# Attention with a memory read, plus mixture-of-experts and shared-expert feed-forward

A Trainium2 kernel in raw Bass, and a series of changes to it. Each change is traced through the code, then its result is given.

Five engine queues run in one `nc.Block()`, ordered only by hand-written semaphores. Queries and keys are split into three bf16 parts and stacked in DRAM; SP loads the stacks into `q_st` and `k_st`, and the 32 attention steps form scores with extra rows that subtract the row maximum. `att` is one buffer with several lives: shared-expert weights and products first, then stacks and probabilities, then the split expert weights, then the late shared-expert work. The 39 expert tiles run through `over_tiles`, which writes out tiles at both ends and loops over pairs between them, alternating two buffers by `a`. The late half of the shared expert splits its weights and activations into high and low parts that the tensor engine multiplies.

## The inputs

The reference program's inputs, by name, type and shape:

~~~text
L0_attn_x: float32 [4, 512, 256]
L0_attn_Wq: float32 [256, 256]
L0_attn_Wk: float32 [64, 256]
L0_attn_Wv: float32 [64, 256]
L0_attn_memory: float32 [64, 64]
L0_attn_memory_norm: float32 [64, 1]
L0_attn_memory_weight: float32 [1]
L0_ffn_router_w: float32 [256, 8]
L0_ffn_w1: float32 [8, 256, 1024]
L0_ffn_w2: float32 [8, 512, 256]
L0_ffn_w_gate: float32 [256, 1024]
L0_ffn_w_up: float32 [256, 1024]
L0_ffn_w_down: float32 [1024, 256]
~~~

## The kernel

This version passes the check below. Parts that the changes do not touch are left out, as marked.

~~~python
from contextlib import ExitStack
import numpy as np
import concourse.bass as bass
from concourse import mybir
F32 = mybir.dt.float32
BF16 = mybir.dt.bfloat16
F32R = mybir.dt.float32r
I32 = mybir.dt.int32
U32 = mybir.dt.uint32
ALU = mybir.AluOpType
ACT = mybir.ActivationFunctionType
X_AXIS = mybir.AxisListType.X
P = 128
def wait(eng, sem, value):
    if isinstance(value, int) and value <= 0:
        return
    eng.wait_ge(sem, value)
def build(nc, x, wqT, wkT, wvT, memory, memory_norm, memory_weight, router_w, w1, w2, w_gate, w_up, w_down, out):
    BATCH, SEQ, D = x.shape
    T = BATCH * SEQ
    NT = T // P
    KD = D // P
    DKV = wkT.shape[1]
    DH = 8
    H = DKV // DH
    G = D // DKV
    ST = SEQ // P
    STEPS = BATCH * H
    E, _, F2 = w1.shape
    F = F2 // 2
    FS = w_gate.shape[1]
    TOPK = 2
    TILES = (T * TOPK + E * (P - 1)) // P
    SLOTS = TILES * P
    SCALE = float(np.float32(1.0 / np.sqrt(np.float32(DH))))
    EPS = 1e-5
    Q_PART = (0, 0, 1, 1, 0, 2)
    K_PART = (0, 1, 0, 1, 2, 0)
    NC = len(Q_PART)
    R = NC * DH
    RM = R + 3
    HALF = 64
    PAIR = G // 2
    MEMW = DKV + 1
    assert (D, DKV, H, G, ST, E, F, FS, TILES) == (256, 64, 8, 4, 4, 8, 512, 1024, 39)
    q_stacks = nc.dram_tensor("q_stacks", [G, H, R, T], BF16, kind="Internal").ap()
    k_stacks = nc.dram_tensor("k_stacks", [H, R, T], BF16, kind="Internal").ap()
    slot_x = nc.dram_tensor("slot_x", [SLOTS, D], F32, kind="Internal").ap()
    slot_y = nc.dram_tensor("slot_y", [SLOTS, D], F32, kind="Internal").ap()
    x_rows = x.rearrange("b s d -> (b s) d")
    out_rows = out.rearrange("b s d -> (b s) d")
    with ExitStack() as ctx:
        def sb(name, shape, dt=F32):
            return ctx.enter_context(nc.sbuf_tensor(name, shape, dt))
        def sem(name):
            return ctx.enter_context(nc.semaphore(name))
        ps = ctx.enter_context(nc.psum_tensor("ps", [P, 8, 512], F32))
# ... lines 58 to 60 left out
        with nc.sbuf_tensor("split", [P, 24576], F32R) as split:
            pass
        big = sb("big", [P, 24576])
        with nc.sbuf_tensor("att_r", [P, 9216], F32R) as att_r:
            pass
        att = sb("att", [P, 9216])
        o_sb = sb("o_sb", [P, 2, 512])
        v_all = sb("v_all", [P, NT, DKV])
# ... lines 69 to 85 left out
        iota_e = sb("iota_e", [P, E])
        iota_t = sb("iota_t", [P, TILES])
        full_at = sb("full_at", [P, NT])
        onehot = sb("onehot", [P, TOPK * NT, E], BF16)
# ... lines 90 to 93 left out
        slot = sb("slot", [P, TOPK * NT], U32)
        expert_f = sb("expert_f", [P, TILES])
        expert = sb("expert", [P, TILES], I32)
        mden = sb("mden", [P, 2, 2, G])
        smax = sb("smax", [P, 2, 16])
# ... lines 99 to 107 left out
        gt = big[:, 23312:23440].rearrange("p (e c) -> p e c", e=E)
        le = big[:, 23440:23440 + TILES * E].rearrange("p (j e) -> p j e", e=E)
        qf = big[:, 0:4096].rearrange("p (m t) -> p m t", m=KD)
        qr = big[:, 4096:8192].rearrange("p (m t) -> p m t", m=KD)
        qc = [big[:, 8192 + 2048 * n:8192 + 2048 * (n + 1)].bitcast(BF16).rearrange("p (m t) -> p m t", m=KD)
              for n in range(3)]
        kv = big[:, 14336:16384]
        kf = kv[0:DKV, :]
        kr = big[0:DKV, 16384:18432]
        qe = big[:, 14336:18432].rearrange("p (m t) -> p m t", m=KD)
        kc = [big[0:DKV, 18432 + 1024 * n:18432 + 1024 * (n + 1)].bitcast(BF16) for n in range(3)]
        wq_sb = big[:, 21504:22016].rearrange("p (k n) -> p k n", k=KD)
        wkv_sb = big[:, 22016:22272].rearrange("p (k n) -> p k n", k=KD)
        mtmp = big[:, 4096:6144].rearrange("p (a d) -> p a d", a=8)
        w1_sb = big[:, 0:16384].rearrange("p (e k n) -> p e k n", e=E, k=KD)
        w2_sb = big[:, 16384:24576].rearrange("p (e k n) -> p e k n", e=E, k=F // P)
        probs = att[:, 0:4096].rearrange("p (a g s) -> p a g s", a=2, g=G)
        q_st = [att[:, c:c + 512].bitcast(BF16).rearrange("p (g s) -> p g s", g=PAIR)
                for c in (6144, 6656, 7168, 4096)]
        k_st = [att[:, c:c + 256].bitcast(BF16) for c in (8192, 8448, 8704, 4608)]
        wg_sb = att[:, 0:2048].rearrange("p (k n) -> p k n", k=KD)
        wu_sb = att[:, 2048:4096].rearrange("p (k n) -> p k n", k=KD)
        wd_sb = att[:, 4096:6144].rearrange("p (k n) -> p k n", k=FS // P)
        sh_silu = att[:, 6144:7168].rearrange("p (a n) -> p a n", a=2)
        late_silu = att[:, 0:1024].rearrange("p (a n) -> p a n", a=2)
        sh_h = att[:, 7168:8192].rearrange("p (a n) -> p a n", a=2)
        silu_buf = [sh_silu, xnT[:, :, 0:512]]
        h_buf = [sh_h, o_sb]
        wg_late = att[:, 6912:8960].rearrange("p (k n) -> p k n", k=KD)
        wu_late = xnT[:, :, 0:FS]
        wd_late = [v_all[:, 4 * f:4 * f + 4, :].rearrange("p c n -> p (c n)") for f in range(4)] + \
                  [o_sb[:, f // 2, D * (f % 2):D * (f % 2 + 1)] for f in range(4)]
        w_hi, w_lo = [[split[:, 1536 * f + 768 * n:1536 * f + 768 * (n + 1)] for f in range(FS // P)] for n in range(2)]
        x_hi, x_lo = [split[:, 12288 + 2048 * n:14336 + 2048 * n].rearrange("p (k n) -> p k n", k=KD) for n in range(2)]
        h_hi, h_lo = [[split[:, 16384 + 1536 * a + 512 * n:16896 + 1536 * a + 512 * n] for n in range(3)]
                      for a in range(2)]
        h_full = [att[:, 1024 + 512 * n:1536 + 512 * n] for n in range(3)]
        xnf = xn[:, :, :].rearrange("p c d -> p (c d)")
        e_xT0 = xnf[:, 0:256].rearrange("p (k n) -> p k n", k=KD)
        e_w_hi, e_w_lo = [[att_r[:, c:c + KD * F2].rearrange("p (k n) -> p k n", k=KD) for c in cs]
                          for cs in ((0, 4864), (2048, 6912))]
        e_x_hi, e_x_lo = [[att_r[:, c:c + D].rearrange("p (k n) -> p k n", k=KD) for c in cs]
# ... lines 150 to 205 left out
        max_done = sem("max_done")
        maxT_in_psum = sem("maxT_in_psum")
        negm_ready = sem("negm_ready")
        m_hi = sem("m_hi")
        m_res = sem("m_res")
        m_mid = sem("m_mid")
        m_ready = sem("m_ready")
        scores_ready = sem("scores_ready")
        probs_ready = sem("probs_ready")
        v_head_ready = sem("v_head_ready")
        pv_done = sem("pv_done")
        o_copied = sem("o_copied")
        oT_in_psum = sem("oT_in_psum")
        oT_copied = sem("oT_copied")
        rden_ready = sem("rden_ready")
        o_ready = sem("o_ready")
        o_added = sem("o_added")
        w12_loaded = sem("w12_loaded")
        ex_loaded = [sem(f"ex_loaded{n}") for n in range(2)]
        exT_in_psum = sem("exT_in_psum")
        exT_ready = sem("exT_ready")
        ex_lo_ready = sem("ex_lo_ready")
        ew_hi_ready = sem("ew_hi_ready")
        ew_hi_first = sem("ew_hi_first")
        ew_lo_ready = sem("ew_lo_ready")
        up_done = sem("up_done")
        silu_done = sem("silu_done")
        h_ready = sem("h_ready")
        hT_in_psum = sem("hT_in_psum")
        hT_ready = sem("hT_ready")
        y_in_psum = sem("y_in_psum")
        y_ready = sem("y_ready")
        y_stored = [sem(f"y_stored{n}") for n in range(2)]
        shw_loaded = sem("shw_loaded")
        gathered = [sem(f"gathered{a}") for a in range(2)]
        s_up = sem("s_up")
        s_silu = sem("s_silu")
        s_h = sem("s_h")
        s_hused = sem("s_hused")
# ... lines 245 to 249 left out
        x_lo_ready = sem("x_lo_ready")
        w_hi_ready = sem("w_hi_ready")
        w_lo_ready = sem("w_lo_ready")
        h_hi_ready = sem("h_hi_ready")
        h_lo_ready = sem("h_lo_ready")
        block = ctx.enter_context(nc.Block())
        NF = FS // P
        RING = (4, 5, 7)
        TURNS, MAX_AT, OUT_AT = 18, 4, 13
        def turn_of(u):
            return u + (u >= MAX_AT) + (u >= OUT_AT - 1)
        UNITS = ((0, 2), (2, 5), (5, 8), (8, 12))
        def live(j):
            return not isinstance(j, int) or 0 <= j < TILES
        def over_tiles(eng, tile):
            for j in range(4):
                tile(j, j // 2, j % 2)
            with eng.Fori(2, TILES // 2 - 1) as pair:
                for a in range(2):
                    tile(pair * 2 + a, pair, a)
            for j in range(TILES // 2 * 2 - 2, TILES + 2):
                tile(j, j // 2, j % 2)
        FIRST = 2 * NF
        LAST = 2 * NF
        HIDDEN = {2: range(0, 2), 3: range(2, 4), 4: range(4, 7), 5: range(7, 10), 6: range(10, 13), 7: range(13, 16)}
        NLOOP = STEPS // 4
        PAIRS = STEPS // 2
        @block.sync
        def _(sp):
            for n in range(4):
                sp.dma_start(acc[:, 4 * n:4 * n + 4, :],
                             x_rows[512 * n:512 * (n + 1), :].rearrange("(c p) d -> p c d", p=P))\
                  .then_inc(x_loaded[n], 16)
            sp.dma_start(wkv_sb[:, :, 0:DKV], wkT.rearrange("(k p) n -> p k n", p=P)).then_inc(proj_loaded, 16)
            sp.dma_start(wq_sb, wqT.rearrange("(k p) n -> p k n", p=P)).then_inc(proj_loaded, 16)
            sp.dma_start(wkv_sb[:, :, DKV:2 * DKV], wvT.rearrange("(k p) n -> p k n", p=P)).then_inc(proj_loaded, 16)
            sp.wait_ge(router_zero, 1)
            sp.dma_start(router[:, :, 0:E], router_w.rearrange("(k p) n -> p k n", p=P)).then_inc(proj_loaded, 16)
            sp.dma_start(wg_sb, w_gate.rearrange("(k p) n -> p k n", p=P)).then_inc(shw_loaded, 16)
            sp.dma_start(wu_sb, w_up.rearrange("(k p) n -> p k n", p=P)).then_inc(shw_loaded, 16)
            sp.dma_start(wd_sb, w_down.rearrange("(k p) n -> p k n", p=P)).then_inc(shw_loaded, 16)
            sp.dma_start(mixw[:, 0:1], memory_weight.partition_broadcast(P)).then_inc(small_loaded, 16)
            sp.wait_ge(mem_zero, 1)
            for a in range(2):
                sp.dma_start(mem_w[DKV * a:DKV * (a + 1), MEMW * a:MEMW * a + DKV], memory).then_inc(mem_loaded, 16)
                sp.dma_start(mem_w[DKV * a:DKV * (a + 1), MEMW * a + DKV:MEMW * (a + 1)], memory_norm)\
                  .then_inc(mem_loaded, 16)
            sp.wait_ge(consts_ready, 1)
            sp.dma_start(slot_x.rearrange("(j p) d -> p j d", p=P),
                         zeros[:, :].unsqueeze(1).to_broadcast([P, TILES, D])).then_inc(slots_cleared, 16)
            def ones_below(n):
                for half in range(2):
                    sp.dma_start(k_st[n][HALF * half + R:HALF * half + RM, :], ones[0:3, :]).then_inc(ones_rows, 16)
            for n in range(3):
                ones_below(n)
            for part, done in ((0, part_hi), (1, part_mid), (2, part_lo)):
                sp.wait_ge(done, 1)
                for c in range(NC):
                    if K_PART[c] == part:
                        sp.dma_start(k_stacks[:, DH * c:DH * (c + 1), :], kc[part][:, :]).then_inc(stacks_written, 16)
            for part, done in ((0, part_hi), (1, part_mid), (2, part_lo)):
                for m in range(KD):
                    sp.wait_ge(done, 2 + m)
                    for c in range(NC):
                        if Q_PART[c] == part:
                            sp.dma_start(q_stacks[2 * m:2 * m + 2, :, DH * c:DH * (c + 1), :], qc[part][:, m, :])\
                              .then_inc(stacks_written, 16)
            sp.wait_ge(stacks_written, 16 * NC * (1 + KD))
            def load_stack(b, h, n):
                for half in range(2):
                    rows = slice(HALF * half, HALF * half + R)
                    sp.dma_start(q_st[n][rows, :, :],
                                 q_stacks.rearrange("(g two) h r t -> two g h r t", two=2)[
                                     half, :, bass.ds(h, 1), :, bass.ds(b * SEQ, SEQ)].rearrange("g o r t -> r (o g) t"))\
                      .then_inc(stack_loaded[n], 16)
                    sp.dma_start(k_st[n][rows, :],
                                 k_stacks[bass.ds(h, 1), :, bass.ds(b * SEQ, SEQ)].rearrange("o r t -> r (o t)"))\
                      .then_inc(stack_loaded[n], 16)
            def m_rows(i, s):
                sp.wait_ge(m_ready, i + 1)
                for half in range(2):
                    for c in range(3):
                        row = HALF * half + R + c
                        sp.dma_start(q_st[s % 4][row:row + 1, :, :].rearrange("o g s -> o (g s)"),
                                     m_parts[8 * half:8 * half + 8, s % 2, c, :]).then_inc(m_loaded[s % 2], 16)
            sp.wait_ge(s_hused, NF)
            load_stack(0, 0, 0)
            load_stack(0, 1, 1)
            sp.wait_ge(s_hused, 2 * NF)
            ones_below(3)
            load_stack(0, 2, 2)
            def steps(b, h0, last):
                for s in range(4):
                    i = b * H + (h0 + s)
                    m_rows(i, s)
                    if last and s > 0:
                        continue
                    wait(sp, scores_ready, i * 16)
                    if h0 == 4 and s > 0:
                        load_stack(b + 1, s - 1, (s + 3) % 4)
                    else:
                        load_stack(b, h0 + s + 3, (s + 3) % 4)
            steps(0, 0, False)
            steps(0, 4, False)
            with sp.Fori(1, BATCH - 1) as b:
                steps(b, 0, False)
                steps(b, 4, False)
            steps(BATCH - 1, 0, False)
            def load_x(j, a):
                wait(sp, exT_in_psum, j - 1)
                sp.dma_start(e_x[:, a, :], slot_x[bass.ds(j * P, P), :]).then_inc(ex_loaded[a], 16)
# ... lines 361 to 364 left out
            def store_y(j, a):
                sp.wait_ge(y_ready, j + 1)
                sp.dma_start(slot_y[bass.ds(j * P, P), :], e_y[:, a, :]).then_inc(y_stored[a], 16)
            def tile(j, pair, a):
                if live(j + 2):
                    load_x(j + 2, a)
                if live(j - 2):
                    store_y(j - 2, a)
# ... lines 373 to 384 left out
        def _(pool):
            count = [0]
            def link(ins):
                count[0] += 1
                ins.then_inc(pool_step, 1)
                pool.wait_ge(pool_step, count[0])
# ... lines 391 to 401 left out
            pool.iota(iota_e[:, :], pattern=[[1, E]], base=0, channel_multiplier=0,
                      allow_small_or_imprecise_dtypes=True)
            pool.iota(iota_t[:, :], pattern=[[1, TILES]], base=0, channel_multiplier=0,
                      allow_small_or_imprecise_dtypes=True)
            pool.iota(full_at[:, :], pattern=[[P, NT]], base=0, channel_multiplier=0,
# ... lines 407 to 409 left out
            def scatter(first, count):
                for n in range(first, first + count):
                    pool.indirect_dma_start(
                        out=slot_x, out_offset=bass.IndirectOffsetOnAxis(ap=slot[:, n:n + 1], axis=0),
                        in_=xn[:, n % NT, :], in_offset=None).then_inc(scattered, 16)
            pool.wait_ge(v_copied, 2)
            def stage_v(i, b, h, s):
                wait(pool, pv_done, ST * (i - 1))
                first = (DH + 1) * (s % 2)
                pool.tensor_copy(v_head[:, s % 2, :, first:first + DH],
                                 v_all[:, bass.ds(b * ST, ST), bass.ds(h * DH, DH)]).then_inc(v_head_ready, 1)
# ... lines 421 to 450 left out
            SCATTERS = {1: (0, 5), 2: (5, 5), 3: (10, 5), 4: (15, 5), 5: (20, 4), 6: (24, 4), 7: (28, 4)}
            def steps(blk, b, h0, first=False):
                for s in range(4):
                    i = blk * 4 + s
                    if not (first and s == 0):
                        stage_v(i, b, h0 + s, s)
                        split_m(i, s, blk * 2 + s // 2)
                    if isinstance(i, int) and 1 <= i < 8:
                        scatter(*SCATTERS[i])
                    if s == 1 and not first:
                        add_o(blk * 2 - 1, 1, b if h0 == 4 else b - 1, (h0 - 2) % H)
                    if s == 3:
                        add_o(blk * 2, 0, b, h0)
            steps(0, 0, 0, first=True)
            steps(1, 0, 4)
            with pool.Fori(1, BATCH) as b:
                steps(b * 2, b, 0)
                steps(b * 2 + 1, b, 4)
            add_o(PAIRS - 1, 1, BATCH - 1, H - 2)
            for a in range(2):
                pool.wait_ge(y_stored[a], 16 * ((TILES + 1 - a) // 2))
            for n in range(NT // 4):
                wait(pool, s_mix, 8 * (n - 1))
# ... lines 474 to 480 left out
        def _(act):
            def sqrt_var(n):
                act.wait_ge(var_ready, n + 1)
                act.activation(sd[:, 4 * n:4 * n + 4], meanvar[:, 4 * n:4 * n + 4, 1], ACT.Sqrt).then_inc(sd_ready, 1)
            def copy_xT(n):
                act.wait_ge(xT_in_psum, n + 1)
                act.activation(xnT[:, n % 2, 512 * (n // 2):512 * (n // 2 + 1)], ps[:, n % 4, :], ACT.Copy)\
                   .then_inc(xT_copied, 1)
            def copy_qk(u):
                n, part = divmod(u, 3)
                act.wait_ge(qk_in_psum, u + 1)
                if part == 0:
                    ins = act.activation(kv[:, 512 * n:512 * (n + 1)], ps[:, 4 + u % 4, :], ACT.Copy)
                else:
                    ins = act.activation(qf[:, part - 1, 512 * n:512 * (n + 1)], ps[:, 4 + u % 4, :], ACT.Copy)
                ins.then_inc(qk_copied, 1)
# ... lines 497 to 517 left out
            def silu_shared(n, f):
                act.wait_ge(s_up, n * (2 * NF) + (2 * f + 1))
                wait(act, s_h, n * NF + max(f - 1, 0))
                act.activation(silu_buf[n][:, f % 2, :], ps[:, f % 2 * (1 - n), :], ACT.Silu).then_inc(s_silu, 1)
            def q_hi(m):
                act.activation(qc[0][:, m, :], qf[:, m, :], ACT.Copy).then_inc(part_hi, 1)
            def k_mid():
                act.wait_ge(residual, 1)
                act.activation(kc[1], kr, ACT.Copy).then_inc(part_mid, 1)
            def q_mid(m):
                act.wait_ge(residual, 2 + m)
                act.activation(qc[1][:, m, :], qr[:, m, :], ACT.Copy).then_inc(part_mid, 1)
            def q_tanh():
                act.wait_ge(q_elu_parts, 1)
                act.activation(qr, qr, ACT.Tanh, scale=0.5).then_inc(q_elu_parts, 1)
            def q_exp():
                act.wait_ge(q_min, 1)
                act.activation(qe, qr, ACT.Exp).then_inc(q_elu_parts, 1)
# ... lines 536 to 543 left out
            def negate_max(i, s):
                act.wait_ge(maxT_in_psum, i + 1)
                wait(act, m_ready, i - 1)
                act.activation(negm[:, s % 2, :], ps[0:16, RING[MAX_AT % 3], 0:P], ACT.Copy, scale=-1.0)\
                   .then_inc(negm_ready, 1)
            def evacuate_o(pair, a):
                act.wait_ge(pv_done, 2 * ST * (pair + 1))
                wait(act, oT_in_psum, pair - 1)
                act.activation(o_sb[:, a, :], ps[:, 6, :], ACT.Copy).then_inc(o_copied, 1)
            def copy_oT(pair, a):
                act.wait_ge(oT_in_psum, pair + 1)
                wait(act, o_ready, pair - 1)
                act.activation(oT_sb[:, a, :, :].rearrange("p (w two) n -> p w (two n)", two=2),
                               ps[:, RING[OUT_AT % 3], :].rearrange("p (w n) -> p w n", n=32)[:, :, 0:2 * (DH + 1)],
                               ACT.Copy).then_inc(oT_copied, 1)
            def copy_ex(j, a):
                act.wait_ge(exT_in_psum, j + 1)
                wait(act, up_done, (j - 1) * 2)
                place = e_xT0 if isinstance(j, int) and j == 0 else e_x_hi[a]
                act.activation(place, ps[:, 2, 0:D].rearrange("p (k n) -> p k n", k=KD), ACT.Copy)\
                   .then_inc(exT_ready, 1)
            def round_w1(j, a):
                e = act.value_load(expert[0:1, bass.ds(j, 1)], min_val=0, max_val=E - 1)
                wait(act, up_done, (j - 1) * 2)
                for k in range(KD):
                    act.activation(e_w_hi[a][:, k, :], w1_sb[:, bass.ds(e, 1), k, :].rearrange("p o n -> p (o n)"),
                                   ACT.Copy).then_inc(ew_hi_ready, 1)
            def exps(blk, s, first=False, last=False):
                i = blk * 4 + s
# ... lines 573 to 589 left out
            def load_expert(n):
                act.dma_start(w1_sb[:, n, :, :], w1[n].rearrange("(k p) n -> p k n", p=P)).then_inc(w12_loaded, 16)
                act.dma_start(w2_sb[:, n, :, :], w2[n].rearrange("(k p) n -> p k n", p=P)).then_inc(w12_loaded, 16)
            LATE = {-4: (4, 5), -3: (6,), -2: (7,), -1: ()}
            negate_max(0, 0)
            for i in range(4):
# ... lines 596 to 599 left out
                load_expert(i)
            with act.Fori(1, NLOOP - 1) as blk:
                for s in range(4):
                    exps(blk, s)
# ... lines 604 to 610 left out
            def load_shared():
                act.wait_ge(pv_done, ST * STEPS)
                act.dma_start(wu_late, w_up.rearrange("(k p) n -> p k n", p=P)).then_inc(shw_loaded, 16)
                act.dma_start(v_all[:, :, :].rearrange("p (f c) n -> p f (c n)", f=4),
                              w_down[0:4 * P, :].rearrange("(f p) n -> p f n", p=P)).then_inc(shw_loaded, 16)
                act.dma_start(o_sb[:, :, :].rearrange("p a (f n) -> p (a f) n", n=D),
                              w_down[4 * P:8 * P, :].rearrange("(f p) n -> p f n", p=P)).then_inc(shw_loaded, 16)
            def load_gate():
                act.wait_ge(up_done, 2 * (TILES - 1))
                act.dma_start(wg_late, w_gate.rearrange("(k p) n -> p k n", p=P)).then_inc(shw_loaded, 16)
            def split_x(n):
                act.activation(x_hi[:, :, 512 * n:512 * (n + 1)], xnT[:, :, 512 * (n + 2):512 * (n + 3)], ACT.Copy)\
                   .then_inc(x_hi_ready, 1)
            def split_w(f):
                act.activation(w_hi[f][:, 0:256].rearrange("p (k n) -> p k n", k=KD),
                               wg_late[:, :, P * f:P * (f + 1)], ACT.Copy)
                act.activation(w_hi[f][:, 256:512].rearrange("p (k n) -> p k n", k=KD),
                               wu_late[:, :, P * f:P * (f + 1)], ACT.Copy)
                act.activation(w_hi[f][:, 512:768], wd_late[f], ACT.Copy).then_inc(w_hi_ready, 1)
            def silu_g(j, a):
                act.wait_ge(up_done, j * 2 + 1)
                wait(act, h_ready, j - 1)
                act.activation(e_silu[:, a, :], ps[:, 4 * a, :], ACT.Silu).then_inc(silu_done, 1)
            def copy_y(j, pair, a):
                act.wait_ge(y_in_psum, j + 1)
                wait(act, y_stored[a], pair * 16)
                act.activation(e_y[:, a, :], ps[:, 6 + a, 0:D], ACT.Copy).then_inc(y_ready, 1)
            def tile(j, pair, a):
                if live(j + 1) and not (isinstance(j, int) and j == 0):
                    round_w1(j + 1, 1 - a)
                if live(j):
                    silu_g(j, a)
                if isinstance(j, int) and j == TILES - 1:
                    load_gate()
                if live(j + 1) and not (isinstance(j, int) and j == 0):
                    copy_ex(j + 1, 1 - a)
                if isinstance(j, int) and j == TILES + 1:
                    act.wait_ge(y_in_psum, TILES)
                    act.wait_ge(shw_loaded, 112)
                    split_x(0)
                    split_w(0)
                if live(j - 2):
                    copy_y(j - 2, pair - 1, a)
                if isinstance(j, int) and j == 3:
                    load_shared()
            over_tiles(act, tile)
            split_w(1)
            for m in range(LAST):
                act.wait_ge(s_up, 2 * (FIRST + m) + 1)
                act.wait_ge(s_h, FIRST + max(m - 1, 0))
                act.activation(late_silu[:, m % 2, :], ps[:, m % 2, :], ACT.Silu).then_inc(s_silu, 1)
                if m == 2:
                    split_x(1)
                if m + 2 < NF:
                    split_w(m + 2)
                act.wait_ge(s_h, FIRST + m + 1)
                wait(act, s_hused, FIRST + m - 2 if m > 2 else 0)
                act.activation(h_hi[m % 3], h_full[m % 3], ACT.Copy).then_inc(h_hi_ready, 1)
        @block.vector
        def _(dve):
            count = [0]
            def link(ins):
                count[0] += 1
                ins.then_inc(dve_step, 1)
                dve.wait_ge(dve_step, count[0])
            for n in range(4):
# ... lines 677 to 709 left out
            W = TOPK * NT
# ... lines 711 to 714 left out
            def res(n, f, r, c):
                dve.wait_ge(part_hi, n)
                dve.tensor_tensor(r, f, c, ALU.subtract).then_inc(residual, 1)
            def low(n, r, c, out_part):
                dve.wait_ge(part_mid, n)
                dve.wait_ge(residual, n)
                dve.tensor_tensor(out_part, r, c, ALU.subtract).then_inc(part_lo, 1)
            def elu_min():
                dve.wait_ge(part_lo, 3)
                dve.tensor_scalar_min(qr, qf, 0.0).then_inc(q_min, 1)
            def elu_mult(m):
                dve.wait_ge(q_elu_parts, 2)
                link(dve.scalar_tensor_tensor(qr[:, m, :], qe[:, m, :], 1.0, qr[:, m, :], ALU.add, ALU.mult))
            def elu_add(m):
                dve.scalar_tensor_tensor(qf[:, m, :], qf[:, m, :], 0.0, qr[:, m, :], ALU.max, ALU.add)\
                   .then_inc(sigma_ready, 1)
            def copy_ranks():
                dve.wait_ge(ranks_in_psum, 1)
                dve.tensor_copy(rank[:, :, :].rearrange("p w e -> p (w e)"), ps[:, 3, 0:W * E])
                ins = dve.tensor_copy(total[:, :, :].rearrange("p w e -> p (w e)"), ps[:, 3, W * E:2 * W * E])
                ins.then_inc(ranks_copied, 1)
                dve.wait_ge(ranks_copied, 1)
# ... lines 737 to 747 left out
            def count_tiles():
# ... lines 749 to 758 left out
                assert csrc is expert_sum
                link(dve.tensor_tensor(le, expert_sum[:, :].unsqueeze(1).to_broadcast([P, TILES, E]),
                                       iota_t[:, :].unsqueeze(2).to_broadcast([P, TILES, E]), ALU.is_le))
                link(dve.tensor_reduce(expert_f[:, :], le, X_AXIS, ALU.add))
                dve.tensor_scalar_min(expert[:, :], expert_f[:, :], float(E - 1)).then_inc(experts_known, 1)
# ... lines 764 to 781 left out
            def shared_h(n, f):
                dve.wait_ge(s_silu, n * NF + (f + 1))
                dve.wait_ge(s_up, n * (2 * NF) + (2 * f + 2))
                wait(dve, s_hused, n * NF + max(f - 1, 0))
                dve.tensor_tensor(h_buf[n][:, f % 2, :], silu_buf[n][:, f % 2, :],
                                  ps[:, 1 if n == 1 else 2 + f % 2, :], ALU.mult).then_inc(s_h, 1)
            def row_of(c):
                return acc[:, bass.ds(c, 1), :].rearrange("p o d -> p (o d)")
            def add_shared(n):
                dve.wait_ge(s_hused, n * NF + NF)
                for c in range(4):
                    row = row_of(n * 4 + c)
                    dve.tensor_tensor(row, row, ps[:, 4 + c, 0:D], ALU.add).then_inc(s_add, 1)
            def maxima(i, s, v, bank):
                dve.wait_ge(a_ready, i * 8 + (v + 1))
                if v == 0:
                    wait(dve, maxT_in_psum, i - 1)
                dve.reduce_max(smax[:, s % 2, :].rearrange("p (half v) -> p half v", half=2)[:, :, v],
                               ps[:, bank:bank + 2, :], X_AXIS).then_inc(max_done, 1)
# ... lines 801 to 815 left out
            for n in range(2):
                for f in range(NF):
                    tiles = HIDDEN.get(f, ()) if n == 1 else ()
                    for v in tiles[:2]:
                        maxima(v // 8, v // 8, v % 8, 2)
# ... lines 821 to 830 left out
            for n in range(NT // 2):
                dve.wait_ge(mem_in_psum, n + 1)
                read = ps[:, 2 * (n % 2):2 * (n % 2) + 2, 0:G * MEMW].rearrange("p a (g n) -> p a g n", g=G)
                link(dve.reciprocal(mden[:, n % 2, :, :], read[:, :, :, DKV]))
                wait(dve, mem_added, n - 3)
                for a in range(2):
                    last = dve.scalar_tensor_tensor(
                        mtmp[:, 2 * (n % 4) + a, :].rearrange("p (g n) -> p g n", g=G), read[:, a, :, 0:DKV],
                        mixw[:, 2:3], mden[:, n % 2, a, :].unsqueeze(2).to_broadcast([P, G, DKV]),
                        ALU.mult, ALU.mult)
                last.then_inc(mem_used, 1)
            def rest_w1(j, a, k):
                e = dve.value_load(expert[0:1, bass.ds(j, 1)], min_val=0, max_val=E - 1)
                w = w1_sb[:, bass.ds(e, 1), k, :].rearrange("p o n -> p (o n)")
                if isinstance(j, int) and j == 1:
                    dve.tensor_copy(e_w_hi[a][:, k, :], w).then_inc(ew_hi_first, 1)
                    dve.wait_ge(ew_hi_first, k + 1)
                else:
                    dve.wait_ge(ew_hi_ready, (j - 2) * 2 + (k + 1))
                dve.tensor_tensor(e_w_lo[a][:, k, :], w, e_w_hi[a][:, k, :], ALU.subtract).then_inc(ew_lo_ready, 1)
            def rest_x(j, a):
                dve.wait_ge(exT_ready, j + 1)
                dve.tensor_tensor(e_x_lo[a], ps[:, 2, 0:D].rearrange("p (k n) -> p k n", k=KD), e_x_hi[a],
                                  ALU.subtract).then_inc(ex_lo_ready, 1)
            def finish_o(pair, a):
                dve.wait_ge(oT_copied, pair + 1)
                wait(dve, o_added, pair - 1)
                o = oT_sb[:, a, :, :]
                dve.reciprocal(rden[:, a, :], o[:, :, DH]).then_inc(rden_ready, 1)
                dve.wait_ge(rden_ready, pair + 1)
                dve.scalar_tensor_tensor(otmp[:, a, :, :], o[:, :, 0:DH], mixw[:, 3:4],
                                         rden[:, a, :].unsqueeze(2).to_broadcast([P, 32, DH]), ALU.mult, ALU.mult)\
                   .then_inc(o_ready, 1)
            def step(blk, s, first=False, ahead=True):
# ... lines 865 to 870 left out
            for i in range(4):
                step(0, i, first=i == 0)
            with dve.Fori(1, NLOOP - 1) as blk:
                for s in range(4):
                    step(blk, s)
# ... lines 876 to 884 left out
            def copy_hT(j, a):
                dve.wait_ge(hT_in_psum, j + 1)
                wait(dve, y_in_psum, j - 1)
                dve.tensor_copy(e_hT[:, a, :, :].rearrange("p k n -> p (k n)"), ps[:, 3, :]).then_inc(hT_ready, 1)
            def make_h(j, a):
                dve.wait_ge(silu_done, j + 1)
                dve.wait_ge(up_done, j * 2 + 2)
                wait(dve, hT_in_psum, j - 1)
                dve.tensor_tensor(e_h[:, a, :], e_silu[:, a, :], ps[:, 4 * a + 1, :], ALU.mult).then_inc(h_ready, 1)
            def tile(j, pair, a):
                ahead = live(j + 1) and not (isinstance(j, int) and j == 0)
                if ahead:
                    for k in range(KD):
                        rest_w1(j + 1, 1 - a, k)
                if live(j):
                    make_h(j, a)
                if ahead:
                    rest_x(j + 1, 1 - a)
                if live(j - 1):
                    copy_hT(j - 1, 1 - a)
            def low_x(n):
                dve.wait_ge(x_hi_ready, n + 1)
                dve.tensor_tensor(x_lo[:, :, 512 * n:512 * (n + 1)], xnT[:, :, 512 * (n + 2):512 * (n + 3)],
                                  x_hi[:, :, 512 * n:512 * (n + 1)], ALU.subtract).then_inc(x_lo_ready, 1)
# ... lines 909 to 929 left out
            MIXES = {3: (0, 0), 4: (0, 1), 5: (1, 0), 6: (1, 1), 10: (2, 0), 11: (2, 1), 12: (3, 0), 13: (3, 1)}
# ... lines 931 to 933 left out
            for m in range(LAST):
                dve.wait_ge(s_silu, FIRST + m + 1)
                dve.wait_ge(s_up, 2 * (FIRST + m) + 2)
                wait(dve, s_hused, FIRST + m - 2 if m > 2 else 0)
                dve.tensor_tensor(h_full[m % 3], late_silu[:, m % 2, :], ps[:, 2 + m % 2, :], ALU.mult).then_inc(s_h, 1)
                if m == 2:
                    low_x(1)
# ... lines 941 to 951 left out
        def _(pe):
# ... lines 953 to 964 left out
            def project_qk(u):
# ... lines 966 to 968 left out
                for k in range(KD):
                    tokens = xnT[:, k, 512 * n:512 * (n + 1)]
                    if part == 0:
                        last = pe.matmul(ps[:, 4 + u % 4, :], wkv_sb[:, k, :], tokens,
                                         start=k == 0, stop=k == KD - 1)
                    else:
                        last = pe.matmul(ps[:, 4 + u % 4, :], wq_sb[:, k, P * (part - 1):P * part], tokens,
                                         start=k == 0, stop=k == KD - 1)
# ... lines 977 to 1014 left out
            def hidden_max(tiles, n):
                if n < len(tiles):
                    v = tiles[n]
                    pe.wait_ge(ranks_copied, 1)
                    scores_for_max(v // 8, v // 8, 0, v % 8, hidden=True)
            def scores_for_max(i, s, blk, v, hidden=False):
                if v == 0:
                    pe.wait_ge(stack_loaded[s], blk * 64 + 64)
                if hidden:
                    bank = 2
                    wait(pe, max_done, i * 8 + v)
                else:
                    bank = 2 * (v % 2)
                    if isinstance(i, int) and i == 2 and v < 2:
# ... lines 1029 to 1031 left out
                for half in range(2):
                    rows = slice(HALF * half, HALF * half + R)
                    last = pe.matmul(ps[:, bank + half, :], q_st[s][rows, g, P * st:P * (st + 1)], k_st[s][rows, :],
                                     start=True, stop=True)
                last.then_inc(a_ready, 1)
            def shared_group(n):
                for f in range(NF):
                    tiles = HIDDEN.get(f, ()) if n == 1 else ()
                    if n == 0:
                        wait(pe, s_h, max(f - 1, 0))
                        banks = f % 2, 2 + f % 2
                    else:
                        pe.wait_ge(s_h, n * NF + f)
                        banks = 0, 1
# ... lines 1046 to 1049 left out
                    elif n > 0:
                        shared_down(n - 1, NF - 1)
            pe.wait_ge(shw_loaded, 48)
            pe.wait_ge(v_copied, 2)
            pe.wait_ge(logits_copied, 1)
# ... lines 1055 to 1058 left out
            W = TOPK * NT
# ... lines 1060 to 1064 left out
            def bank_free(i, turn, outputs=0):
# ... lines 1066 to 1070 left out
                elif back == OUT_AT:
                    wait(pe, oT_copied, outputs)
                else:
                    v = back - (back > MAX_AT) - (back > OUT_AT)
                    wait(pe, probs_ready, i * 16 + (v + 1))
            def transpose_max(i, s):
                pe.wait_ge(max_done, i * 8 + 8)
                bank_free(i - 1, MAX_AT)
                pe.transpose(ps[0:16, RING[MAX_AT % 3], 0:P], smax[:, s % 2, :], ident[:, :])\
                  .then_inc(maxT_in_psum, 1)
# ... lines 1081 to 1097 left out
            def transpose_o(pair, a):
                pe.wait_ge(o_copied, pair + 1)
                if isinstance(pair, int) and pair == PAIRS - 1:
                    pe.wait_ge(probs_ready, STEPS * 16)
                else:
                    bank_free(pair * 2 + 2, OUT_AT)
                for st in range(ST):
# ... lines 1105 to 1117 left out
            def transpose_x(j, pair, a):
                pe.wait_ge(ex_loaded[a], pair * 16 + 16)
                if isinstance(j, int) and j == 1:
                    pe.wait_ge(exT_ready, 1)
                else:
                    wait(pe, ex_lo_ready, j - 1)
                for k in range(KD):
# ... lines 1125 to 1133 left out
            def up(j, a):
# ... lines 1135 to 1137 left out
                for n in range(2):
                    for count, (xs, ws) in enumerate(((e_x_hi, e_w_hi), (e_x_lo, e_w_hi), (e_x_hi, e_w_lo))):
                        for k in range(KD):
                            last = pe.matmul(ps[:, 4 * a + n, :], xs[a][:, k, :], ws[a][:, k, F * n:F * (n + 1)],
                                             start=count == 0 and k == 0, stop=count == 2 and k == KD - 1)
                    last.then_inc(up_done, 1)
            def step(blk, s, first=False, ahead=True, last=False):
# ... lines 1145 to 1147 left out
                for t in range(ST):
                    for g in range(PAIR):
                        v = PAIR * t + g
                        for half in range(2):
                            if not (last and turn_of(2 * v + half) - 3 == MAX_AT):
                                bank_free(i, turn_of(2 * v + half), pair if s % 2 == 0 else 0)
                        for half in range(2):
                            rows = slice(HALF * half, HALF * half + RM)
                            pe.matmul(ps[:, RING[turn_of(2 * v + half) % 3], :], k_st[s][rows, P * t:P * (t + 1)],
                                      q_st[s][rows, g, :], start=True, stop=True).then_inc(scores_ready, 1)
                        if ahead:
# ... lines 1159 to 1175 left out
            for i in range(4):
                step(0, i, first=i == 0)
            with pe.Fori(1, NLOOP - 1) as blk:
                for s in range(4):
                    step(blk, s)
# ... lines 1181 to 1197 left out
            def tile(j, pair, a):
                if live(j) and not (isinstance(j, int) and j == 0):
                    up(j, a)
                if live(j - 1):
                    transpose_h(j - 1, 1 - a)
                if live(j + 1) and not (isinstance(j, int) and j == 0):
                    transpose_x(j + 1, pair + a, 1 - a)
                if live(j - 2):
                    down(j - 2, a)
# ... lines 1207 to 1210 left out
            def split_up(m):
                n, f = m // NF, m % NF
                tokens = slice(512 * n, 512 * (n + 1))
                wait(pe, s_h, FIRST + m - 1 if m > 1 else 0)
                for w in range(2):
                    for count, (weights, xs, w_sem, x_sem) in enumerate((
# ... lines 1217 to 1225 left out
            def split_down(m):
                f = m % NF
                pe.wait_ge(h_lo_ready, m + 1)
                if m == 0:
                    pe.wait_ge(y_ready, TILES)
                if f == 0:
                    pe.wait_ge(s_add, 4 * (2 + m // NF))
# ... lines 1233 to 1245 left out
def kernel(L0_attn_x, L0_attn_Wq, L0_attn_Wk, L0_attn_Wv, L0_attn_memory, L0_attn_memory_norm, L0_attn_memory_weight,
           L0_ffn_router_w, L0_ffn_w1, L0_ffn_w2, L0_ffn_w_gate, L0_ffn_w_up, L0_ffn_w_down):
    import concourse.bacc as bacc
    from concourse.bass_utils import run_bass_kernel_spmd
    arrays = {
# ... lines 1251 to 1257 left out
    args = [nc.dram_tensor(name, a.shape, mybir.dt.from_np(a.dtype), kind="ExternalInput").ap()
            for name, a in arrays.items()]
    out = nc.dram_tensor("out", arrays["x"].shape, F32, kind="ExternalOutput").ap()
# ... lines 1261 to 1264 left out
~~~

## The check

Each version is built for the chip and then run in the instruction-level simulator with its race detector on. The run must end, and the outputs must be finite and agree with the reference within bounds. A version can fail by a data race (a PSUM bank conflict among them), a semaphore race, a deadlock, NaN or inf, wrong values, a read of memory that it has not written, or a refusal by the build. The simulator fills memory that was never written with NaN and refuses most reads of bytes that still belong to an earlier tile.

## Change 1, to the kernel above

~~~diff
--- before.py
+++ after.py
@@ -226,7 +226,6 @@
         exT_ready = sem("exT_ready")
         ex_lo_ready = sem("ex_lo_ready")
         ew_hi_ready = sem("ew_hi_ready")
-        ew_hi_first = sem("ew_hi_first")
         ew_lo_ready = sem("ew_lo_ready")
         up_done = sem("up_done")
         silu_done = sem("silu_done")
@@ -843,10 +842,8 @@
                 e = dve.value_load(expert[0:1, bass.ds(j, 1)], min_val=0, max_val=E - 1)
                 w = w1_sb[:, bass.ds(e, 1), k, :].rearrange("p o n -> p (o n)")
                 if isinstance(j, int) and j == 1:
-                    dve.tensor_copy(e_w_hi[a][:, k, :], w).then_inc(ew_hi_first, 1)
-                    dve.wait_ge(ew_hi_first, k + 1)
-                else:
-                    dve.wait_ge(ew_hi_ready, (j - 2) * 2 + (k + 1))
+                    dve.tensor_copy(e_w_hi[a][:, k, :], w).then_inc(ew_hi_ready, 1)
+                dve.wait_ge(ew_hi_ready, (j - 1) * 2 + (k + 1))
                 dve.tensor_tensor(e_w_lo[a][:, k, :], w, e_w_hi[a][:, k, :], ALU.subtract).then_inc(ew_lo_ready, 1)
             def rest_x(j, a):
                 dve.wait_ge(exT_ready, j + 1)
~~~

The semaphore `ew_hi_first` is removed, so the vector engine's copies for tile 1 now raise `ew_hi_ready`, and `rest_w1` always waits for `(j - 1) * 2 + (k + 1)`. Two things are to be checked: whether increments from `round_w1` for tile 2 can never stand in for the vector engine's own in the tile 1 waits, and whether each later threshold matches the combined count of both engines.

For tile 1, `rest_w1` issues `dve.tensor_copy(e_w_hi[a][:, k, :], w)`, which now raises `ew_hi_ready`, and then waits for 1 at `k = 0` and for 2 at `k = 1`. The other producer is `round_w1`, which the scalar engine's `tile` first calls at `j = 1`, for tile 2, raising the same semaphore once per `k`. Its guard there is `wait(act, up_done, (j - 1) * 2)`, a wait for 2. `make_h` waits for `j * 2 + 2`, so those two counts belong to tile 0. The guard covers neither tile 1's copies nor their waits.

The later thresholds add up: the vector engine gives 2, each tile from 2 on gives 2, and tile 2 waits for 3 and 4.

The total does not say who raised it, however. With tile 0's products done and the first copy still running, the scalar engine's increment can meet the wait for 1. The subtraction may then read `e_w_hi[1][:, 0, :]` before the copy has written it; the Trainium skill's VectorE page says queue order does not protect such a read.

Verdict: it fails with a semaphore race.

Result: the version failed with a semaphore race.

~~~text
SemaphoreRace: Activation (I-2032) increments semaphore 180:ew_hi_ready from 2 to 3 and is not ordered after DVE (I-3119)'s wait for it >= 1, which can be met by DVE (I-3111) (incremented it to 1) and also by this update: on hardware the wait may pass after either.
~~~

## Change 2, to the kernel above

~~~diff
--- before.py
+++ after.py
@@ -218,6 +218,7 @@
         oT_in_psum = sem("oT_in_psum")
         oT_copied = sem("oT_copied")
         rden_ready = sem("rden_ready")
+        rden_scaled = sem("rden_scaled")
         o_ready = sem("o_ready")
         o_added = sem("o_added")
         w12_loaded = sem("w12_loaded")
@@ -262,9 +263,9 @@
         def live(j):
             return not isinstance(j, int) or 0 <= j < TILES
         def over_tiles(eng, tile):
-            for j in range(4):
+            for j in range(6):
                 tile(j, j // 2, j % 2)
-            with eng.Fori(2, TILES // 2 - 1) as pair:
+            with eng.Fori(3, TILES // 2 - 1) as pair:
                 for a in range(2):
                     tile(pair * 2 + a, pair, a)
             for j in range(TILES // 2 * 2 - 2, TILES + 2):
~~~

The change declares a semaphore `rden_scaled` and lets `over_tiles` write out six tiles before its loop, which now starts at pair 3. Two things are to be checked: whether every engine still runs each tile exactly once, in order and with the same `pair` and `a`, and whether `rden_scaled`, which the diff neither raises nor waits on, leaves all other semaphores' counts and the semaphore budget intact.

`TILES` is 39, so the loop ends before pair 18 and the tail runs `j` from 36 to 40. The kernel wrote out 0 to 3 and looped pairs 2 to 17, tiles 4 to 35. Now 0 to 5 are written out and pairs 3 to 17 give tiles 6 to 35. For tiles 4 and 5, `j // 2` is 2 and `j % 2` is 0 and 1, the values the loop passed. As integers they meet tests such as `j == 0`, `j == 1`, `j == 3` and `j == TILES - 1`, but the calls pass only tiles 2 to 7 to helpers that test 0 or 1, and 4 and 5 match none. `live` is true for 2 to 7. The printed thresholds stay positive, as in `copy_y(2, 1, 0)` waiting for 16, so `wait` drops none. Each tile runs once with the same waits.

`sem` enters one `nc.semaphore` per name, and each wait goes through its own handle. The printed code names fewer than 100 semaphores; the Trainium skill's architecture overview gives 256 per core. An unused handle moves no count.

Verdict: it passes the check.

Result: the version passed the check.

## Change 3, to the kernel above

~~~diff
--- before.py
+++ after.py
@@ -124,7 +124,7 @@
         probs = att[:, 0:4096].rearrange("p (a g s) -> p a g s", a=2, g=G)
         q_st = [att[:, c:c + 512].bitcast(BF16).rearrange("p (g s) -> p g s", g=PAIR)
                 for c in (6144, 6656, 7168, 4096)]
-        k_st = [att[:, c:c + 256].bitcast(BF16) for c in (8192, 8448, 8704, 4608)]
+        k_st = [att[:, c:c + 256].bitcast(BF16) for c in (7680, 7936, 8192, 4608)]
         wg_sb = att[:, 0:2048].rearrange("p (k n) -> p k n", k=KD)
         wu_sb = att[:, 2048:4096].rearrange("p (k n) -> p k n", k=KD)
         wd_sb = att[:, 4096:6144].rearrange("p (k n) -> p k n", k=FS // P)
@@ -226,7 +226,6 @@
         exT_ready = sem("exT_ready")
         ex_lo_ready = sem("ex_lo_ready")
         ew_hi_ready = sem("ew_hi_ready")
-        ew_hi_first = sem("ew_hi_first")
         ew_lo_ready = sem("ew_lo_ready")
         up_done = sem("up_done")
         silu_done = sem("silu_done")
@@ -297,11 +296,9 @@
             sp.wait_ge(consts_ready, 1)
             sp.dma_start(slot_x.rearrange("(j p) d -> p j d", p=P),
                          zeros[:, :].unsqueeze(1).to_broadcast([P, TILES, D])).then_inc(slots_cleared, 16)
-            def ones_below(n):
+            for n in range(4):
                 for half in range(2):
                     sp.dma_start(k_st[n][HALF * half + R:HALF * half + RM, :], ones[0:3, :]).then_inc(ones_rows, 16)
-            for n in range(3):
-                ones_below(n)
             for part, done in ((0, part_hi), (1, part_mid), (2, part_lo)):
                 sp.wait_ge(done, 1)
                 for c in range(NC):
@@ -336,7 +333,6 @@
             load_stack(0, 0, 0)
             load_stack(0, 1, 1)
             sp.wait_ge(s_hused, 2 * NF)
-            ones_below(3)
             load_stack(0, 2, 2)
             def steps(b, h0, last):
                 for s in range(4):
@@ -843,10 +839,8 @@
                 e = dve.value_load(expert[0:1, bass.ds(j, 1)], min_val=0, max_val=E - 1)
                 w = w1_sb[:, bass.ds(e, 1), k, :].rearrange("p o n -> p (o n)")
                 if isinstance(j, int) and j == 1:
-                    dve.tensor_copy(e_w_hi[a][:, k, :], w).then_inc(ew_hi_first, 1)
-                    dve.wait_ge(ew_hi_first, k + 1)
-                else:
-                    dve.wait_ge(ew_hi_ready, (j - 2) * 2 + (k + 1))
+                    dve.tensor_copy(e_w_hi[a][:, k, :], w).then_inc(ew_hi_ready, 1)
+                dve.wait_ge(ew_hi_ready, (j - 1) * 2 + (k + 1))
                 dve.tensor_tensor(e_w_lo[a][:, k, :], w, e_w_hi[a][:, k, :], ALU.subtract).then_inc(ew_lo_ready, 1)
             def rest_x(j, a):
                 dve.wait_ge(exT_ready, j + 1)
~~~

The change moves three `k_st` buffers down in `att`, writes all four buffers' ones rows early, and replaces `ew_hi_first` with `ew_hi_ready`. Two things are to be checked: whether the early ones rows share no bytes with `wd_sb` or `sh_h` while those are in use, and whether the tile 1 waits in `rest_w1` can be met only by the vector engine's own copies.

`wd_sb` is columns 4096 to 6143 of `att`, 256 per `k`; `k_st[3]` is 4608 to 4863, exactly `wd_sb[:, 2, :]`. SP issues the `wd_sb` load, which raises `shw_loaded`, and then, after waits on `mem_zero` and `consts_ready`, the ones rows for `n = 3`. SP does not wait on `shw_loaded` between the two. The Trainium skill's DMA page states that sharing a queue does not order two DMAs' writes; only the completion semaphore does.

The two writes therefore race on partitions 48 to 50 and 112 to 114. Ones last corrupts `w_down`; weights last erases the ones. `sh_h` is a second fault: its upper half, 7680 to 8191, is the new `k_st[0]` and `k_st[1]`, and `shared_h` overwrites it at `f = 1`. That store needs `s_up` from products made after `shw_loaded` reaches 48, so it comes after the `wd_sb` load has landed and later in the run, though no wait orders it after the ones rows.

At the second place, `round_w1` for tile 2 raises `ew_hi_ready` after only `up_done` 2, tile 0's count, so it can meet tile 1's waits. That lies later still, among the expert tiles.

Verdict: it fails with a data race.

Result: the version failed with a data race.

~~~text
RaceCondition: Single-core race (core 0)
WRITE(att) without proper synchronization with prior op WRITE(att) that updates shw_loaded to 48, but this WRITE only waited on shw_loaded >= 0. Both are SDMA packets (numbered per (queue, engine) ring, over the whole run, in the order their producers registered them): prior is packets on HWDGE queue of SP (qSPDynamicHW) engines 0,1,2,3,4,5,6,7,8,9,10,11,12,13,14,15 (#10 on engine 0); current is packets on HWDGE queue of SP (qSPDynamicHW) engines 0,1,2 (#23 on engine 0): the two DMAs spray these bytes over their engines differently (or the simulator does not know which engine moves which byte  [cut]
[cut]
~~~

## Change 4, to the kernel above

~~~diff
--- before.py
+++ after.py
@@ -646,7 +646,7 @@
                     copy_ex(j + 1, 1 - a)
                 if isinstance(j, int) and j == TILES + 1:
                     act.wait_ge(y_in_psum, TILES)
-                    act.wait_ge(shw_loaded, 112)
+                    act.wait_ge(shw_loaded, 96)
                     split_x(0)
                     split_w(0)
                 if live(j - 2):
@@ -658,7 +658,7 @@
             for m in range(LAST):
                 act.wait_ge(s_up, 2 * (FIRST + m) + 1)
                 act.wait_ge(s_h, FIRST + max(m - 1, 0))
-                act.activation(late_silu[:, m % 2, :], ps[:, m % 2, :], ACT.Silu).then_inc(s_silu, 1)
+                act.activation(sh_silu[:, m % 2, :], ps[:, m % 2, :], ACT.Silu).then_inc(s_silu, 1)
                 if m == 2:
                     split_x(1)
                 if m + 2 < NF:
~~~

The scalar engine's wait before `split_x(0)` drops from 112 to 96 on `shw_loaded`, and the late Silu writes `sh_silu` instead of `late_silu`. Two things are to be checked: whether a count of 96 guarantees that `wg_late` has landed before `split_w(0)` reads it, and whether `sh_silu` is what the product into `h_full` reads and is clear of `wg_late` while `split_w` needs it.

`shw_loaded` rises by 16 per DMA: SP's `wg_sb`, `wu_sb` and `wd_sb` make 48, the three in `load_shared` make 96, and `load_gate`, the only load of `wg_late`, makes 112. `load_gate` is issued at `j == TILES - 1` and the wait stands at `j == TILES + 1`, with the gate DMA possibly in flight. The first six DMAs alone reach 96. So can a mix in which the gate's engine increments replace some from `load_shared`; the Trainium skill's DMA page warns of this when DMAs share a semaphore. The count of 96 does not say which of the last four transfers have landed, so the wait is a race, and `split_w(0)` may read `wg_late` before it arrives.

The second place is also faulty. The vector engine still computes `h_full[m % 3]` from `late_silu[:, m % 2, :]`, columns 0 to 1023, while the scalar engine now fills `sh_silu`, columns 6144 to 7167. The product would read what `e_w_hi[0]` left there. `sh_silu` also overlaps `wg_late` at 6912 to 7167. This loop follows `over_tiles`, so the wait is met first.

Verdict: it fails with a semaphore race.

Result: the version failed with a semaphore race.

~~~text
SemaphoreRace: Activation (I-2295) waits for semaphore $192 shw_loaded >= 96, which can be met by Activation (I-2110) (incremented it to 64), Activation (I-2111) (incremented it to 80), Activation (I-2112) (incremented it to 96) and also by Activation (I-2111) (incremented it to 80), Activation (I-2112) (incremented it to 96), Activation (I-2286) (incremented it to 112): on hardware the wait may pass after either.
~~~
